# A change to a kernel

A Trainium2 kernel in raw Bass. Each change is traced through the code before it is run; then its result is given, and at the end why.

## The inputs

The reference program's inputs, by name, type and shape:

~~~text
L0_attn_x: float32 [4, 1024, 512]
L0_attn_Wq: float32 [512, 512]
L0_attn_Wk: float32 [512, 512]
L0_attn_Wv: float32 [512, 512]
L0_attn_Wo: float32 [512, 512]
L0_attn_rms_w: float32 [512]
L0_ffn_W_syn: float32 [2048, 512]
L0_ffn_b_syn: float32 [2048]
L0_ffn_W_out: float32 [512, 2048]
L0_ffn_b_out: float32 [512]
L0_ffn_gamma: float32 [512]
L0_ffn_beta: float32 [512]
~~~

## The kernel

This version passes the check below. Parts that the changes do not touch are left out, as marked.

~~~python
from contextlib import ExitStack
import concourse.bass as bass
from concourse import mybir
F32 = mybir.dt.float32
F16 = mybir.dt.float16
BF16 = mybir.dt.bfloat16
I32 = mybir.dt.int32
ALU = mybir.AluOpType
ACT = mybir.ActivationFunctionType
AX = mybir.AxisListType
P = 128
E = 512
H, DH = 16, 32
HG = H // 4
N = 2048
# ... lines 16 to 19 left out
CHUNKS = 8
RING = 5
XS = 256.0
# ... lines 23 to 34 left out
def build(nc, x, Wq, Wk, Wv, Wo, rms_w, W_syn, b_syn, W_out, b_out, gamma, beta,
          t_rot, t_dmask, t_qdec, t_kdec, t_rc, t_keep, t_ident, t_iota, out):
    ctx = ExitStack()
    with ctx:
# ... lines 39 to 48 left out
        rot = sb("rot", [P, CHUNKS, 3, 8], F32)
        dmask = sb("dmask", [P, H, P], F32)
# ... lines 51 to 54 left out
        ident = sb("ident", [P, P], F32)
# ... lines 56 to 62 left out
        boutx = sb("boutx", [P, E], F32)
        gam = sb("gam", [P, E], F32)
        bet = sb("bet", [P, E], F32)
# ... lines 66 to 122 left out
        syn_thr, out_thr = (pc[:, 21:22], pc[:, 22:23]), (pc[:, 46:47], pc[:, 47:48])
        bs16 = cand[:, 1, 0:N // P]
# ... lines 125 to 128 left out
        out_in = [area1[:, 3 * N:4 * N], area1[:, 3 * N:4 * N], syn_in[0], syn_in[1]]
# ... lines 130 to 133 left out
        out_t = [slot4, hl[:, 0, :], slot4, hl[:, 1, :]]
        out_other = [signs_b, unused, signs_b, hl[:, 0, :]]
        proj = [pb("proj0"), pb("proj1")]
        sbank = [pb("sbank0"), pb("sbank1"), pb("sbank2")]
        p_av, p_ffn, p_wo = pb("p_av"), pb("p_ffn"), pb("p_wo")
        SCORES = [1, 2, 0, 1]
        flips = {1: [sbank[1], sbank[2], p_av, p_ffn], 3: [sbank[1], sbank[2], p_av, p_ffn]}
        x_flips = [[sbank[1], sbank[2]], [p_av, sbank[0]]]
        rowsums = {"syn": p_wo[:, 8:12], "out": p_wo[:, 16:20]}
# ... lines 143 to 152 stand in the diff
            "aT_ready", "factor_step", "diag_ready", "factors_spread", "an_ready", "ah_ready", "al_ready", "sq_ready", "kv_done", "ss_done", "veR_ready", "rstdR_ready", "wo_done", "att_added",
            "sq_sum", "kvs_ready", "stateD_ready", "state_ready",
            "guess_step", "guess_ready", "sum1", "sum2", "sum3", "nt_step", "w_out", "seg_done", "top_step",
            "fail_ready", "fail_all", "fail_count", "general", "thr_ready", "h_ready", "hi_ready", "lo_ready", "hiT", "loT",
            "ffn_done", "y_ready", "yst", "rD_ready", "yn_ready", "yg_ready", "out_ready", "out_stored", "seed", "passed")}
        block = ctx.enter_context(nc.Block())
        class Tile:
            def __init__(self, i, k):
                self.n = i * 2 + k
                self.par = k % 2
                self.half = i + k // 2
# ... lines 164 to 175 left out
        def stage(i, p, k):
            t = Tile(i, p + k)
            return t if 0 <= t.n < NT else None
        @block.sync
        def _(sp):
            ws = W_syn.rearrange("(b p) d -> p b d", p=P)
            wt = W_out.rearrange("(b p) n -> p b n", p=P)
            def rows(vector, n):
                return vector.rearrange("(a n) -> a n", a=1).broadcast_to([P, n])
            def load(dst, src, name):
# ... lines 186 to 196 stand in the diff
                for dst, src in ((qdec, t_qdec), (kdec, t_kdec), (rc, t_rc), (keep, t_keep), (iota, t_iota)):
                    load(dst, src, "tables_loaded")
            def load_wo():
                load(rmsw, rms_w, "wo_loaded")
                load(wo_in, Wo.rearrange("(b p) n -> p b n", p=P), "wo_loaded")
            def x_transposed(a):
                wait(sp, "xh_ready", a, 1, 1)
                wait(sp, "xl_ready", a, 1, 1)
                wait(sp, "z_done", a, 4, -4)
                sp.dma_start_transpose(xT[:, a.par], xhl.rearrange("p a n -> p (a n)")).then_inc(S["xT_ready"], 16)
            def qk_transposed(b):
                for m, name in enumerate(("qST", "kST")):
                    wait(sp, "qk_lo", b, 2, m + 1)
                    wait(sp, "scores_done", b, 4, 0)
                    sp.dma_start_transpose(qkst[:, m], qks[:, m].rearrange("p h a d -> p (h a d)")).then_inc(S[name], 16)
            def syn_transposed(q, n):
                sp.wait_ge(S["syn_tern"], n)
# ... lines 214 to 233 stand in the diff
                sp.wait_ge(S["synT2"], 16)
                load_x(3)
# ... lines 236 to 242 stand in the diff
                nxt = stage(i, p, 3)
                def high_transposes():
                    wait(sp, "hi_ready", u, 1, 1)
                    wait(sp, "ffn_done", u, 1, 0)
# ... lines 247 to 259 stand in the diff
                if d:
                    wait(sp, "out_ready", d, 1, 1)
                    sp.dma_start(out[d.n * P:(d.n + 1) * P, :], o).then_inc(S["out_stored"], 16)
                if nxt and nxt.n >= 4:
                    wait(sp, "out_ready", nxt, 1, -RING + 1)
                    if nxt.n == 4:
                        sp.wait_ge(S["outT0"], 16)
                    sp.dma_start(slot(xr, nxt), x[nxt.n * P:(nxt.n + 1) * P, :]).then_inc(S[f"x_loaded{nxt.par}"], 16)
# ... lines 268 to 277 stand in the diff
            run_steps(sp, step)
            sp.wait_ge(S["out_stored"], 16 * NT)
        @block.scalar
        def _(act):
            def sums(w, parts):
                for q in parts:
                    act.wait_ge(S[f"{w}_loaded{q}"], 16)
                    n = 4 * (w == "out") + q
                    if w == "out":
                        act.wait_ge(*(S["wo_abs"], 1) if q == 0 else (S["out_abs"], (2, 3, 1).index(q) + 1))
                    else:
                        act.wait_ge(*(S["qkv_abs"], 3) if q == 0 else (S["syn_abs"], 1))
                    nc.scalar.activation(signs_b, (out_in if w == "out" else syn_in)[q], ACT.Abs,
                                         accum_out=pc[:, n:n + 1]).then_inc(S[f"{w}_abs"], 1)
            def sign(w, src, dst, thr):
                act.wait_ge(S[f"{w}_thr"], 1)
                nc.scalar.activation(dst, src, ACT.Sign, bias=thr, scale=BELOW).then_inc(S[f"{w}_sign"], 1)
# ... lines 295 to 304 left out
            def wo_rows():
                act.wait_ge(S["wo_scaled"], KB)
                act.wait_ge(S["syn_flip"], 8)
                nc.scalar.activation(signs_b, wo_in.rearrange("p b n -> p (b n)"), ACT.Abs,
                                     accum_out=pc[:, 57:58]).then_inc(S["wo_abs"], 1)
# ... lines 310 to 324 left out
            def qkv_out(b, m):
# ... lines 326 to 329 left out
                dst = qk[:, b.par, m * E:(m + 1) * E] if m < 2 else v[:, b.par, :]
                nc.scalar.activation(dst, proj[(b.par + m) % 2], ACT.Copy,
                                     scale=QS / (WS * XS)).then_inc(S["qkv_out"], 1)
# ... lines 333 to 354 left out
            def prologue():
                first, second = Tile(0, 0), Tile(0, 1)
                load_qkv()
                normalised(first)
# ... lines 359 to 365 left out
                normalised(second)
                qkv_high(1)
                qkv_high(2)
                x_flat(second)
                qkv_out(first, 0)
                sums("syn", (0,))
                qkv_out(first, 1)
                sums("syn", (2,))
                qkv_out(first, 2)
                qkv_out(second, 0)
                sign("syn", syn_in[1], syn_other[1], syn_thr[1])
                sign("syn", syn_in[1], syn_t[1], syn_thr[0])
                qkv_out(second, 1)
                qk_high(first)
                sign("syn", syn_in[3], syn_other[3], syn_thr[1])
                sign("syn", syn_in[3], syn_t[3], syn_thr[0])
                qkv_out(second, 2)
# ... lines 383 to 385 left out
            def step(act, i, p):
                a, b, t, u, d = (stage(i, p, k) for k in (2, 1, 0, -1, -2))
                tile0 = t and t.n == 0
                def heads_state():
                    wait(act, "state_ready", t, 1, 0)
                    if tile0:
                        act.wait_ge(S["constants"], 6)
# ... lines 393 to 396 left out
                if tile0:
                    heads_state()
                if u:
                    wait(act, "factor_step", u, 3, 1)
                    wait(act, "factors_spread", u, 1, 0)
                    nc.scalar.activation(diag, ident, ACT.Copy, scale=step_up).then_inc(S["diag_ready"], 1)
                if t:
                    wait(act, "guess_ready", t, 1, 1)
# ... lines 405 to 416 stand in the diff
                    if u.n == 0:
                        act.wait_ge(S["outT1"], 16)
                    nc.scalar.activation(hl[:, 0, :], masked, ACT.Copy).then_inc(S["hi_ready"], 1)
                if b and not (b.n < 3):
                    qkv_out(b, 0)
                if t:
                    if not tile0:
# ... lines 424 to 432 stand in the diff
                    normalised(a)
                if t:
                    wait(act, "nt_step", t, 5, 5)
                    nc.scalar.activation(unused, z[:, t.par, :], ACT.Sign, bias=nt2, scale=BELOW,
                                         accum_out=s3).then_inc(S["sum3"], 1)
                if tile0:
                    sums("out", (2, 3, 1))
                    sign("out", out_in[2], out_other[2], out_thr[1])
                    sign("out", out_in[2], out_t[2], out_thr[0])
# ... lines 442 to 448 left out
                if t:
                    wait(act, "av_done", t, 4, 4)
                    wait(act, "al_ready", t, 1, 0)
                    nc.scalar.activation(aT.rearrange("p g c -> p (g c)"), p_av, ACT.Copy).then_inc(S["aT_ready"], 1)
                    wait(act, "ss_done", t, 1, 0)
# ... lines 454 to 466 stand in the diff
        def _(pool):
            nc.gpsimd.memset(mhalf, -0.5).then_inc(S["constants"], 1)
            nc.gpsimd.memset(half, 0.5).then_inc(S["constants"], 1)
            nc.gpsimd.memset(ones, 1.0).then_inc(S["constants"], 1)
            nc.gpsimd.memset(ones16, 1.0).then_inc(S["constants"], 1)
            nc.gpsimd.memset(state, 0.0).then_inc(S["constants"], 1)
            nc.gpsimd.memset(stateD.rearrange("p g c -> p (g c)"), 0.0).then_inc(S["constants"], 1)
            pool.wait_ge(S["constants"], 6)
            def power(dst, src, name):
                nc.gpsimd.tensor_tensor(dst, src, mhalf, ALU.pow).then_inc(S[name], 1)
            def low_half(a):
                wait(pool, "xn_ready", a, 1, 1)
                wait(pool, "xh_ready", a, 1, 1)
                nc.gpsimd.tensor_tensor(xhl[:, 1, :], slot(xn, a), xhl[:, 0, :], ALU.subtract).then_inc(S["xl_ready"], 1)
            def biases(a):
                wait(pool, "xl_ready", a, 1, 1)
                nc.gpsimd.tensor_tensor(slot(xn, a), slot(xn, a), boutx, ALU.add).then_inc(S["xnb_ready"], 1)
                nc.gpsimd.tensor_tensor(slot(xr, a), slot(xr, a), bet, ALU.add).then_inc(S["beta_added"], 1)
            def rotary(b):
                wait(pool, "qkv_out", b, 3, 2)
                wait(pool, "inter_done", b, 1, 0)
                trig = rot[:, b.n % CHUNKS]
# ... lines 489 to 498 left out
                nc.gpsimd.tensor_tensor(q4[:, :, :, 0:8], q4[:, :, :, 0:8], r4, ALU.add).then_inc(S["rot_step"], 1)
            def qk_low(b):
                for m in range(2):
                    wait(pool, "qk_hi", b, 2, m + 1)
                    nc.gpsimd.tensor_tensor(qks[:, m, :, 2 - m, :],
                                            qk[:, b.par, m * E:(m + 1) * E].rearrange("p (h d) -> p h d", h=H),
                                            qks[:, m, :, 0, :], ALU.subtract).then_inc(S["qk_lo"], 1)
            def prologue():
                first, second = Tile(0, 0), Tile(0, 1)
                for a in (first, second):
# ... lines 509 to 517 stand in the diff
                rotary(first)
                qk_low(first)
                pool.wait_ge(S["wo_loaded"], 2 * 16)
# ... lines 521 to 528 stand in the diff
                    wait(pool, "veR_ready", u, 1, 1)
                    nc.gpsimd.tensor_tensor(rstdR, veR, mhalf, ALU.pow).then_inc(S["rstdR_ready"], 1)
                if t:
                    wait(pool, "qkv_out", t, 3, 3)
                    wait(pool, "kv_done", t, 1, 0)
                    if t.n == 0:
                        pool.wait_ge(S["tables_loaded"], 5 * 16)
# ... lines 536 to 539 left out
                    wait(pool, "state_ready", t, 1, 0)
                    ch = t.n % CHUNKS
                    k = rc[:, ch, :]
                    nc.gpsimd.tensor_tensor(kvs.rearrange("p (g e) -> p g e", g=HG), state.rearrange("p (g e) -> p g e", g=HG),
                                            k.unsqueeze(2).to_broadcast([P, HG, DH]), ALU.mult).then_inc(S["kvs_ready"], 1)
# ... lines 545 to 550 stand in the diff
                    if u.n == 0:
                        pool.wait_ge(S["outT3"], 16)
                    nc.gpsimd.tensor_tensor(hl[:, 1, :], masked, hl[:, 0, :], ALU.subtract).then_inc(S["lo_ready"], 1)
                if u:
                    wait(pool, "ah_ready", u, 1, 1)
                    nc.gpsimd.tensor_tensor(ahl[:, 1], aT, ahl[:, 0], ALU.subtract).then_inc(S["al_ready"], 1)
                if a:
                    low_half(a)
                if d:
                    wait(pool, "yst", d, 4, 3)
                    nc.gpsimd.tensor_tensor(rD, veD, mhalf, ALU.pow).then_inc(S["rD_ready"], 1)
                if a:
# ... lines 563 to 568 stand in the diff
                    wait(pool, "sq_sum", t, 2, 1)
                    nc.gpsimd.tensor_tensor(sq[:, 0, :], sq[:, 0, :], sq[:, 1, :], ALU.add).then_inc(S["sq_sum"], 1)
                if d:
                    wait(pool, "yn_ready", d, 1, 1)
                    nc.gpsimd.tensor_tensor(y, y, gam, ALU.mult).then_inc(S["yg_ready"], 1)
                if d:
                    wait(pool, "yg_ready", d, 1, 1)
# ... lines 576 to 581 stand in the diff
            run_steps(pool, step)
        @block.tensor
        def _(pe):
            after = {(1, 0): ("qkv_out", 2), (1, 1): ("qkv_out", 3), (0, 3): ("qkv_out", 6), (0, 4): ("qkv_out", 5),
                     (1, 3): ("z_out", 4), (1, 4): ("z_out", 3)}
            def row_flipped(k):
                if k < 3:
                    pe.wait_ge(S["qkv_abs"], k + 1)
                else:
                    pe.wait_ge(*(S["bsyn_max"], 1) if k == 3 else (S["wo_abs"], 1))
                c0 = 24 + k if k < 3 else (40, 57)[k - 3]
                at = k % 4 * P
                nc.tensor.transpose(p_ffn[0:1, at:at + P], pc[:, c0:c0 + 1], ident).then_inc(S["row_ready"], 1)
            def row_spread(k):
                pe.wait_ge(S["row_top"], k + 1)
                spread = p_wo[:, k:k + 1] if k < 4 else p_ffn[:, 0:1]
                nc.tensor.matmul(spread, ones[0:1, :], tops[0:1, k:k + 1], start=True,
                                 stop=True).then_inc(S["row_all"], 1)
            def sums_spread(w):
                if w == "syn":
                    pe.wait_ge(S["syn_abs"], 2)
                    pe.wait_ge(S["syn_absv"], 2)
                else:
                    pe.wait_ge(S["out_abs"], 4)
                c0 = 0 if w == "syn" else 4
# ... lines 607 to 625 left out
            def projection(b, n, between=None):
                wait(pe, "xT_ready", b, 16, 16)
                if b.n < 2 and (b.n, n) in after:
                    pe.wait_ge(S[after[b.n, n][0]], after[b.n, n][1])
                elif n < 2:
                    wait(pe, "z_out", b, 4, n - 1)
                elif n < 5:
                    wait(pe, "qkv_out", b, 3, n - 1)
                else:
                    wait(pe, "z_out", b, 4, n - 4)
                if n < 3:
                    halves = ((0, 0), (1, 0), (0, 1)) if b.n == 0 else ((0, 0), (0, 1), (1, 0))
                    terms = [(k, l, w) for l, w in halves for k in range(KB)] if b.n == 0 else [
                        (k, l, w) for k in range(KB) for l, w in halves]
                    pairs = [(k + KB * l, wqkv[:, w, k, n * E:(n + 1) * E]) for k, l, w in terms]
                else:
                    pairs = [(k, wsynT[:, 4 * (n - 3):4 * (n - 2), k % KB, :]) for k in range(2 * KB)]
                if b.n == 0 and n < 3:
                    pe.wait_ge(S[f"qkv_whi{n}"], 1)
                elif b.n == 0:
                    if n in (3, 5):
                        pe.wait_ge(S[f"synT{n - 3}"], 16)
                    else:
                        pe.wait_ge(S["syn_flat1" if n == 4 else "syn_flat3"], 4)
                bank = proj[(b.par + n) % 2]
                for m, (k, w) in enumerate(pairs):
                    if b.n == 0 and n < 3 and m == 2 * KB:
                        if between:
                            between()
                        pe.wait_ge(S["qkv_wlo"], n + 1)
                    last = nc.tensor.matmul(bank, xT[:, b.par, k, :], w, start=m == 0, stop=m == len(pairs) - 1)
                last.then_inc(S["qkv_done" if n < 3 else "z_done"], 1)
            def q_transposed(t):
                wait(pe, "rot_step", t, 4, 4)
                wait(pe, "veR_ready", t, 1, 0)
                for g in range(HG):
                    last = nc.tensor.transpose(sbank[0][:, g * P:(g + 1) * P],
                                               qk[:, t.par, g * P:(g + 1) * P], ident)
                last.then_inc(S["qT_done"], 1)
            def prologue():
                first, second = Tile(0, 0), Tile(0, 1)
                pe.wait_ge(S["ident_loaded"], 16)
                pe.wait_ge(S["constants"], 6)
                pe.wait_ge(S["ident16_ready"], 1)
                x_flipped(first)
                row_flipped(0)
                row_spread(0)
                row_flipped(1)
                row_spread(1)
                def third_row():
                    row_flipped(2)
                    row_spread(2)
                projection(first, 0, third_row)
# ... lines 679 to 689 stand in the diff
                projection(first, 3)
                syn_flipped(3)
                projection(first, 4)
                projection(first, 5)
                pe.wait_ge(S["syn_flat3"], 4)
                row_flipped(4)
                projection(first, 6)
                row_spread(4)
            def step(pe, i, p):
# ... lines 699 to 723 left out
                def failures():
                    wait(pe, "fail_ready", u, 1, 1)
                    if u.n == 0:
                        pe.wait_ge(S["out_thr"], 1)
# ... lines 728 to 742 left out
                            wait(pe, "loT", d, 16, 16)
                        last = nc.tensor.matmul(p_ffn, hT[:, k, :], woutT[:, k % NB, :], start=k == 0,
                                                stop=k == 2 * NB - 1)
                    last.then_inc(S["ffn_done"], 1)
                if d and not (d.n >= NT - 2):
# ... lines 748 to 764 stand in the diff
                    wait(pe, "sq_ready", t, 1, 0)
                    for g in range(HG):
                        last = nc.tensor.matmul(p_av[:, g * P:(g + 1) * P], stateD[:, g, :], qTd[:, g, :],
                                                start=g == 0, stop=False, skip_group_check=True)
                    last.then_inc(S["inter_done"], 1)
# ... lines 770 to 774 left out
                if u:
                    wait(pe, "ah_ready", u, 1, 1)
                    if u.n == 0:
                        pe.wait_ge(S["wo_low"], 1)
# ... lines 779 to 784 left out
                if b:
                    projection(b, 3)
# ... lines 787 to 790 left out
                if b:
                    projection(b, 4)
# ... lines 793 to 795 left out
                if b:
                    projection(b, 5)
# ... lines 798 to 802 left out
                        last = nc.tensor.matmul(sbank[2][32 * j:32 * j + 32, g * DH:(g + 1) * DH],
                                                qk[:, t.par, E + h * DH:E + (h + 1) * DH],
                                                vd[:, h * DH:(h + 1) * DH], start=True, stop=True)
                    last.then_inc(S["kv_done"], 1)
                if t and t.n == 0:
# ... lines 808 to 813 stand in the diff
                    nc.tensor.matmul(sbank[0][:, 0:1], sq[:, 0, :], ones[:, 0:1], start=True, stop=True).then_inc(S["ss_done"], 1)
                    if t.n == NT - 1:
                        network(Tile(NT // 2 - 1, 0))
            prologue()
            run_steps(pe, step)
        @block.vector
        def _(dve):
            done = [0]
            def then(ins):
                done[0] += 1
                ins.then_inc(S["seed"], 1)
                dve.wait_ge(S["seed"], done[0])
            def pow2(dst, src):
                then(nc.vector.tensor_scalar(dst.bitcast(I32), src.bitcast(I32), 0x7F800000, None, ALU.bitwise_and))
# ... lines 828 to 837 stand in the diff
                nc.vector.tensor_reduce(tops[0:1, k:k + 1], p_ffn[0:1, at:at + P], AX.X,
                                        ALU.max).then_inc(S["row_top"], 1)
            def qkv_factor(m):
                dve.wait_ge(S["row_all"], m + 1)
                bound, pow_, scale = pc[:, 27 + m:28 + m], pc[:, 33 + m:34 + m], pc[:, 36 + m:37 + m]
# ... lines 843 to 846 left out
            def qkv_weights():
                row_topped(0)
# ... lines 849 to 852 left out
                row_topped(1)
                qkv_low(0)
                qkv_factor(1)
                biases()
                row_topped(2)
                qkv_factor(2)
                qkv_low(1)
                qkv_low(2)
# ... lines 861 to 871 stand in the diff
                pow2(pc[:, 60:61], pc[:, 59:60])
                then(nc.vector.reciprocal(pc[:, 58:59], pc[:, 60:61]))
                then(nc.vector.tensor_scalar(wo_back, pc[:, 60:61], 1.0 / (AS * WS), None, ALU.mult))
                nc.vector.tensor_scalar(pc[:, 58:59], pc[:, 58:59], WS, None, ALU.mult).then_inc(S["wo_factor"], 1)
            def qkv_low(m):
                dve.wait_ge(S[f"qkv_whi{m}"], 1)
                dve.wait_ge(S["qkv_scale"], m + 1)
                nc.vector.scalar_tensor_tensor(wqkv[:, 1, :, m * E:(m + 1) * E], qkv_in[:, m], pc[:, 36 + m:37 + m],
# ... lines 880 to 887 stand in the diff
                nc.vector.tensor_tensor(pc[:, 40:41], pc[:, 40:41], pc[:, 42:43], ALU.max).then_inc(S["bsyn_max"], 1)
            def mean_abs(w, c1, scale, thr):
                dve.wait_ge(S[f"{w}_sum"], 1)
                then(nc.vector.reduce_sum(pc[:, c1:c1 + 1], rowsums[w], AX.X))
                then(nc.vector.tensor_scalar(scale, pc[:, c1:c1 + 1], 1.0 / (N * E), None, ALU.mult))
                then(nc.vector.tensor_scalar(thr[0], scale, 1e-8, 0.5, ALU.add, ALU.mult))
                nc.vector.tensor_scalar(thr[1], thr[0], -1.0, None, ALU.mult).then_inc(S[f"{w}_thr"], 1)
                dve.wait_ge(S[f"{w}_thr"], 1)
            def syn_weights():
                mean_abs("syn", 16, scale_syn, syn_thr)
                ternary("syn", syn_in[0], syn_t[0], syn_other[0], syn_thr)
                dve.wait_ge(S["syn_tern"], 1)
                ternary("syn", syn_in[2], syn_t[2], syn_other[2], syn_thr)
# ... lines 901 to 904 left out
                dve.wait_ge(S["rows_loaded"], 2 * 16)
                dve.wait_ge(S["row_all"], 4)
                then(nc.vector.scalar_tensor_tensor(pc[:, 42:43], scale_syn, float(E), p_wo[:, 3:4], ALU.mult, ALU.add))
# ... lines 908 to 911 left out
                then(nc.vector.scalar_tensor_tensor(gs, scale_syn, 0.5 / XS, pc[:, 44:45], ALU.mult, ALU.mult))
                then(nc.vector.tensor_scalar(gb, gb, pc[:, 44:45], None, ALU.mult))
            def row_stats(a):
                dve.wait_ge(S[f"x_loaded{a.par}"], a.half * 16 + 16)
                nc.vector.bn_stats(st6[:, 0, :], slot(xr, a)).then_inc(S["ln_stat"], 1)
                wait(dve, "ln_stat", a, 3, 1)
                nc.vector.bn_aggr(mv, st6[:, 0:1, :]).then_inc(S["ln_stat"], 1)
                wait(dve, "ln_stat", a, 3, 2)
                nc.vector.tensor_scalar(ve, mv[:, 1:2], LN_EPS, 1.0 / (XS * XS), ALU.add, ALU.mult).then_inc(S["ln_stat"], 1)
# ... lines 921 to 923 left out
            def z_chunk(b, n):
# ... lines 925 to 927 left out
                nc.vector.scalar_tensor_tensor(z[:, b.par, n * 512:(n + 1) * 512], proj[(b.par + 3 + n) % 2], gs,
                                               gb[:, n * 512:(n + 1) * 512], ALU.mult, ALU.add).then_inc(S["z_out"], 1)
# ... lines 930 to 934 left out
            def prologue():
                first, second = Tile(0, 0), Tile(0, 1)
                row_stats(first)
                dve.wait_ge(S["ident_loaded"], 16)
                nc.vector.tensor_copy(ident16, ident).then_inc(S["ident16_ready"], 1)
                row_shift(first)
                row_stats(second)
# ... lines 942 to 945 left out
                wait(dve, "xh_ready", first, 1, 1)
                row_shift(second)
                qkv_weights()
                syn_weights()
                dve.wait_ge(S["tables_loaded"], 5 * 16)
                q_decayed(first)
                for n in range(4):
                    z_chunk(first, n)
                    wait(dve, "z_out", first, 4, n + 1)
                    then(nc.vector.bn_stats(seed6[:, n, :], z[:, 0, n * 512:(n + 1) * 512]))
                    if n == 2:
                        row_topped(4)
                then(nc.vector.bn_aggr(pc[:, 50:52], seed6))
                nc.vector.tensor_scalar(pc[:, 52:53], pc[:, 51:52], 1e-30, None, ALU.max).then_inc(S["spread"], 1)
                dve.wait_ge(S["spread_root"], 1)
# ... lines 961 to 963 left out
                nc.vector.scalar_tensor_tensor(nt0, pc[:, 55:56], -1.2816, pc[:, 56:57], ALU.mult,
                                               ALU.add).then_inc(S["guess_ready"], 1)
            def wo_high():
                dve.wait_ge(S["wo_factor"], 1)
                nc.vector.tensor_scalar(wo[:, 0], wo_in, pc[:, 58:59], None, ALU.mult).then_inc(S["wo_high"], 1)
            def wo_low():
                dve.wait_ge(S["wo_high"], 1)
                dve.wait_ge(S["wo_factor"], 1)
                nc.vector.scalar_tensor_tensor(wo[:, 1], wo_in, pc[:, 58:59], wo[:, 0], ALU.mult,
                                               ALU.subtract).then_inc(S["wo_low"], 1)
            def step(dve, i, p):
                a, b, t, u, d = (stage(i, p, k) for k in (2, 1, 0, -1, -2))
                def probs(g):
# ... lines 977 to 979 left out
                    nc.vector.scalar_tensor_tensor(Pr[:, g % 2].rearrange("p j c -> p (j c)"), sbank[SCORES[g]], ppp,
                                                   dmask[:, 4 * g:4 * g + 4, :].rearrange("p j c -> p (j c)"),
                                                   ALU.mult, ALU.mult).then_inc(S["P_ready"], 1)
                def attention_added(u):
# ... lines 984 to 986 left out
                    nc.vector.scalar_tensor_tensor(slot(xr, u), p_wo, att_factor, slot(xr, u), ALU.mult,
                                                   ALU.add).then_inc(S["att_added"], 1)
# ... lines 989 to 997 left out
                def attention_normalised(u):
                    wait(dve, "factors_spread", u, 1, 1)
                    wait(dve, "aT_ready", u, 1, 1)
                    spread = p_wo[:, P:2 * P].unsqueeze(1).to_broadcast([P, HG, P])
                    nc.vector.scalar_tensor_tensor(aT, spread, AS, aT, ALU.mult, ALU.mult).then_inc(S["an_ready"], 1)
# ... lines 1003 to 1012 left out
                if u:
# ... lines 1014 to 1017 left out
                    nc.vector.scalar_tensor_tensor(state, sbank[2][:, 0:P], kp, kvs, ALU.mult, ALU.add).then_inc(S["state_ready"], 1)
                    wait(dve, "ss_done", u, 1, 1)
                    nc.vector.tensor_scalar(veR, sbank[0][:, 0:1], 1.0 / E, LN_EPS, ALU.mult, ALU.add).then_inc(S["veR_ready"], 1)
# ... lines 1021 to 1036 left out
                        nc.vector.tensor_copy(val, fb8[:, TOPK % 8 - 1:TOPK % 8]).then_inc(S["general"], 1)
                    with dve.Else():
                        dve.sem_inc(S["general"], FB)
                    dve.wait_ge(S["general"], u.n * FB + FB)
                    nc.vector.tensor_scalar(thr, val, 0.0, None, ALU.max).then_inc(S["thr_ready"], 1)
                    nc.vector.tensor_scalar(vq, val, -0.25, None, ALU.mult).then_inc(S["guess_step"], 1)
# ... lines 1043 to 1050 stand in the diff
                if t and t.n > 0:
                    q_decayed(t)
                if a:
                    row_stats(a)
                if t:
                    wait(dve, "guess_ready", t, 1, 1)
                    nc.vector.tensor_scalar(pre, nt0, off, None, ALU.subtract).then_inc(S["nt_step"], 1)
                    if t.n == 0:
                        wo_factor()
                        wo_high()
                    wait(dve, "sum1", t, 1, 1)
                    wait(dve, "nt_step", t, 5, 1)
                    nc.vector.tensor_scalar(nt1, s1, ndh, pre, ALU.mult, ALU.add).then_inc(S["nt_step"], 1)
                if a:
                    row_shift(a)
                if t and t.n == 0:
                    wo_low()
                if u:
                    if u.n >= NT - 2:
                        wait(dve, "hi_ready", u, 1, 1)
                        wait(dve, "loT", u, 16, 0)
                        nc.vector.tensor_tensor(hl[:, 1, :], masked, hl[:, 0, :], ALU.subtract).then_inc(S["lo_ready"], 1)
                if d:
                    wait(dve, "ffn_done", d, 1, 1)
# ... lines 1075 to 1081 stand in the diff
                if u:
                    attention_normalised(u)
                if d:
                    wait(dve, "yst", d, 4, 1)
                    nc.vector.bn_aggr(mvD, st6[:, 1:2, :]).then_inc(S["yst"], 1)
                    wait(dve, "yst", d, 4, 2)
                    nc.vector.tensor_scalar(veD, mvD[:, 1:2], LN_EPS * XS * XS, None, ALU.add).then_inc(S["yst"], 1)
                if t:
                    wait(dve, "nt_step", t, 5, 2)
                    nc.vector.tensor_scalar(pre, nt1, off, None, ALU.subtract).then_inc(S["nt_step"], 1)
                    wait(dve, "sum2", t, 1, 1)
                    wait(dve, "nt_step", t, 5, 3)
                    nc.vector.tensor_scalar(nt2, s2, ndh, pre, ALU.mult, ALU.add).then_inc(S["nt_step"], 1)
# ... lines 1095 to 1101 left out
                tile0 = t and t.n == 0
                if t:
                    below()
                if tile0:
                    dve.wait_ge(S["dmask_loaded"], 16)
                if t:
# ... lines 1108 to 1115 stand in the diff
                if b:
                    z_chunk(b, 0)
                if t:
                    probs(2)
                    probs(3)
# ... lines 1121 to 1133 left out
                if tile0:
                    mean_abs("out", 18, scale_out, out_thr)
                    then(nc.vector.scalar_tensor_tensor(so, scale_out, 0.5 * XS / 16384.0, pc[:, 43:44], ALU.mult,
                                                        ALU.mult))
                    z_chunk(b, 3)
                    ternary("out", out_in[3], out_t[3], out_other[3], out_thr)
                if t:
                    wait(dve, "sum3", t, 1, 1)
                    nc.vector.tensor_scalar(rank, s3, -0.5, TOPK - N / 2, ALU.mult, ALU.add).then_inc(S["top_step"], 1)
# ... lines 1143 to 1152 left out
                    wait(dve, "top_step", t, 12, 9)
                    nc.vector.scalar_tensor_tensor(sel, iota, rank, top, ALU.is_equal, ALU.mult,
                                                   accum_out=val).then_inc(S["top_step"], 1)
                    wait(dve, "top_step", t, 12, 10)
                    nc.vector.tensor_scalar(pre, val, 0.0, None, ALU.is_le).then_inc(S["top_step"], 1)
# ... lines 1158 to 1165 stand in the diff
        "L0_ffn_b_syn", "L0_ffn_W_out", "L0_ffn_b_out", "L0_ffn_gamma", "L0_ffn_beta"]
def tables():
    import numpy as np
    f = np.float32
    freq = (f(1.0 / 1024.0) ** np.linspace(0.0, 1.0, DH // 4, dtype=f)).astype(f)
    theta = (np.arange(CHUNKS * P, dtype=f)[:, None] * freq[None, :]).astype(f).astype(np.float64)
    cos, sin = np.cos(theta), np.sin(theta)
    rot = np.stack([cos, sin, -sin], 1).reshape(CHUNKS, P, 3, 8).transpose(1, 0, 2, 3)
# ... lines 1174 to 1178 left out
    dmask = np.where(diff[:, None, :] >= 0, r[None, :, None] ** np.maximum(diff, 0)[:, None, :], 0.0)
# ... lines 1180 to 1185 left out
    return {k: np.ascontiguousarray(a, dtype=f) for k, a in dict(
        t_rot=rot, t_dmask=dmask, t_qdec=qdec, t_kdec=kdec, t_rc=rc, t_keep=keep, t_ident=np.eye(P),
# ... lines 1188 to 1210 left out
~~~

## The check

Each version is built for the chip and then run in the instruction-level simulator with its race detector on. The run must end, and the outputs must be finite and agree with the reference within bounds. A version can fail by a data race, a semaphore race, a deadlock, NaN or inf, wrong values, a read of memory that it has not written, or a refusal by the build. The simulator fills memory that was never written with NaN and refuses most reads of bytes that still belong to an earlier tile.

## Change 1, to the kernel above

~~~diff
--- before.py
+++ after.py
@@ -143,10 +143,10 @@
         S = {k: sem(k) for k in (
             *(f"{w}_loaded{q}" for w in ("syn", "out") for q in range(4)), *(f"qkv_loaded{m}" for m in range(3)),
             "synT0", "synT2", "syn_flip", "syn_flat1", "syn_flat3", "x_flip", *(f"outT{q}" for q in range(4)),
-            "ident_loaded", "ident16_ready", "rot_loaded", "b_loaded", "rows_loaded", "tables_loaded", "dmask_loaded", "wo_loaded", "constants", "stack_zero",
+            "ident_loaded", "ident16_ready", "rot_loaded", "b_loaded", "bb_loaded", "rows_loaded", "tables_loaded", "dmask_loaded", "wo_loaded", "constants", "stack_zero",
             "qkv_abs", "row_ready", "row_top", "row_all", "qkv_scale", "qkv_whi0", "qkv_whi1", "qkv_whi2", "qkv_wlo",
             "bsyn_max", "bout_ready", "syn_abs", "syn_absv", "syn_sum", "syn_thr", "syn_sign", "syn_tern",
-            "out_abs", "out_sum", "out_thr", "out_sign", "out_tern", "wo_scaled", "wo_abs", "wo_factor", "wo_high", "wo_low", "spread", "spread_root",
+            "out_abs", "out_sum", "out_thr", "out_sign", "out_tern", "out_tern3", "wo_scaled", "wo_abs", "wo_factor", "wo_high", "wo_low", "spread", "spread_root",
             "x_loaded0", "x_loaded1", "ln_stat", "r256_ready", "nm_ready", "xn_ready", "xh_ready", "xl_ready", "xT_ready",
             "qkv_done", "z_done", "qkv_out", "z_out", "rot_step", "vd_ready", "beta_added", "xnb_ready",
             "qT_done", "qTd_ready", "qk_hi", "qk_lo", "qST", "kST", "scores_done", "P_ready", "inter_done", "av_done",
@@ -186,11 +186,6 @@
                 sp.dma_start(dst, src).then_inc(S[name], 16)
             def load_x(n):
                 load(xr[:, n, :], x[n * P:(n + 1) * P, :], f"x_loaded{n % 2}")
-            def load_biases():
-                load(rot, t_rot, "rot_loaded")
-                load(boutx, rows(b_out, E), "b_loaded")
-                load(bet, rows(beta, E), "b_loaded")
-                load(bs16, b_syn.rearrange("(p a) -> p a", p=P), "b_loaded")
             def load_tables():
                 load(gb, rows(b_syn, N), "rows_loaded")
                 load(gam, rows(gamma, E), "rows_loaded")
@@ -214,20 +209,22 @@
                 sp.dma_start_transpose(wsynT[:, 4 * q:4 * q + 4].rearrange("p b k t -> p (b k) t"),
                                        syn_t[q]).then_inc(S[f"synT{q}"], 16)
             def prologue():
+                load(ident, t_ident, "ident_loaded")
                 load_x(0)
                 load_x(1)
-                load(ident, t_ident, "ident_loaded")
-                load_biases()
-                sp.wait_ge(S["ln_stat"], 1)
-                load_x(2)
+                load(bs16, b_syn.rearrange("(p a) -> p a", p=P), "b_loaded")
+                load(rot, t_rot, "rot_loaded")
                 sp.wait_ge(S["syn_loaded3"], 16)
                 load_tables()
+                load(boutx, rows(b_out, E), "bb_loaded")
+                load(bet, rows(beta, E), "bb_loaded")
                 load_wo()
+                load_x(2)
+                load(out_in[0], wt[:, 0, :], "out_loaded0")
+                load(dmask, t_dmask, "dmask_loaded")
                 syn_transposed(0, 1)
                 syn_transposed(2, 2)
                 qk_transposed(Tile(0, 0))
-                load(dmask, t_dmask, "dmask_loaded")
-                load(out_in[0], wt[:, 0, :], "out_loaded0")
                 load(out_in[2], wt[:, 2, :], "out_loaded2")
                 sp.wait_ge(S["syn_sign"], 2)
                 load(out_in[3], wt[:, 3, :], "out_loaded3")
@@ -236,7 +233,7 @@
                 sp.wait_ge(S["out_abs"], 1)
                 load(out_in[1], wt[:, 1, :], "out_loaded1")
             def out_transpose(q, n):
-                sp.wait_ge(S["out_tern"], n)
+                sp.wait_ge(S["out_tern3" if q == 3 else "out_tern"], n)
                 sp.dma_start_transpose(woutT[:, :, q * P:(q + 1) * P], out_t[q]).then_inc(S[f"outT{q}"], 16)
             def step(sp, i, p):
                 a, b, u, d = stage(i, p, 2), stage(i, p, 1), stage(i, p, -1), stage(i, p, -2)
@@ -247,13 +244,12 @@
                     if u.n == 0:
                         sp.wait_ge(S["out_sign"], 6)
                     sp.dma_start_transpose(hT[:, 0:NB, :], hl[:, 0, :]).then_inc(S["hiT"], 16)
-                if u and not (u.n == 0):
+                if u:
                     high_transposes()
+                    if u.n == 0:
+                        out_transpose(0, 3)
                 if a:
                     x_transposed(a)
-                if u and u.n == 0:
-                    high_transposes()
-                    out_transpose(0, 4)
                 if u:
                     wait(sp, "lo_ready", u, 1, 1)
                     sp.dma_start_transpose(hT[:, NB:2 * NB, :], hl[:, 1, :]).then_inc(S["loT"], 16)
@@ -268,10 +264,10 @@
                 if b and b.n == 1:
                     sp.wait_ge(S["out_sign"], 2)
                     out_transpose(3, 1)
+                    out_transpose(2, 1)
                     sp.wait_ge(S["out_sign"], 4)
                     load(out_in[0], wt[:, 0, :], "out_loaded0")
-                    out_transpose(2, 2)
-                    out_transpose(1, 3)
+                    out_transpose(1, 2)
                 if b:
                     qk_transposed(b)
             prologue()
@@ -405,12 +401,8 @@
                     wait(act, "z_out", t, 4, 4)
                     wait(act, "av_done", t, 4, 0)
                     if t.n == 1:
-                        act.wait_ge(S["out_tern"], 3)
+                        act.wait_ge(S["out_tern"], 2)
                     nc.scalar.activation(unused, z[:, t.par, :], ACT.Sign, bias=nt0, accum_out=s1).then_inc(S["sum1"], 1)
-                if t and t.n == 1:
-                    act.wait_ge(S["out_loaded0"], 32)
-                    act.wait_ge(S["out_tern"], 2)
-                    sign("out", out_in[0], out_other[0], out_thr[1])
                 if u:
                     wait(act, "h_ready", u, 1, 1)
                     wait(act, "hiT", u, 16, 0)
@@ -424,9 +416,6 @@
                         heads_state()
                     wait(act, "nt_step", t, 5, 2)
                     nc.scalar.activation(unused, z[:, t.par, :], ACT.Sign, bias=nt1, accum_out=s2).then_inc(S["sum2"], 1)
-                if t and t.n == 1:
-                    act.wait_ge(S["outT2"], 16)
-                    sign("out", out_in[0], out_t[0], out_thr[0])
                 if u:
                     attention_high(u)
                 if a:
@@ -454,13 +443,18 @@
                     nc.scalar.activation(sq.rearrange("p g c -> p (g c)"), p_av, ACT.Square).then_inc(S["sq_ready"], 1)
                 if tile0:
                     sign("out", out_in[1], out_other[1], out_thr[1])
-                    act.wait_ge(S["out_tern"], 1)
+                    act.wait_ge(S["out_tern3"], 1)
                     sign("out", out_in[1], out_t[1], out_thr[0])
                 if b:
                     qk_high(b)
                 if tile0:
                     qkv_out(Tile(1, 0), 0)
                     qkv_out(Tile(1, 0), 1)
+                    act.wait_ge(S["out_loaded0"], 32)
+                    act.wait_ge(S["out_tern"], 1)
+                    sign("out", out_in[0], out_other[0], out_thr[1])
+                    act.wait_ge(S["outT2"], 16)
+                    sign("out", out_in[0], out_t[0], out_thr[0])
             prologue()
             run_steps(act, step)
         @block.gpsimd
@@ -509,9 +503,6 @@
                     wait(pool, "ln_stat", a, 3, 3)
                     power(r256, ve, "r256_ready")
                     low_half(a)
-                pool.wait_ge(S["bout_ready"], 1)
-                biases(first)
-                biases(second)
                 pool.wait_ge(S["qkv_wlo"], 3)
                 nc.gpsimd.memset(qks[:, :, :, 3, :], 0.0).then_inc(S["stack_zero"], 1)
                 pool.wait_ge(S["rot_loaded"], 16)
@@ -521,8 +512,16 @@
                 for k in range(KB):
                     nc.gpsimd.tensor_scalar(wo_in[:, k, :], wo_in[:, k, :], rmsw[:, k:k + 1], 1.0, ALU.mult,
                                             ALU.mult).then_inc(S["wo_scaled"], 1)
+                pool.wait_ge(S["bb_loaded"], 2 * 16)
+                nc.gpsimd.tensor_scalar(boutx, boutx, XS, 1.0, ALU.mult, ALU.mult).then_inc(S["bout_ready"], 1)
+                pool.wait_ge(S["bout_ready"], 1)
+                biases(first)
+                biases(second)
                 pool.wait_ge(S["spread"], 1)
                 nc.gpsimd.tensor_tensor(pc[:, 55:56], pc[:, 52:53], half, ALU.pow).then_inc(S["spread_root"], 1)
+            def ternary_of_signs(q, n):
+                pool.wait_ge(S["out_sign"], 2 * n)
+                nc.gpsimd.tensor_tensor(out_t[q], out_t[q], out_other[q], ALU.add).then_inc(S["out_tern"], 1)
             def step(pool, i, p):
                 a, b, t, u, d = (stage(i, p, k) for k in (2, 1, 0, -1, -2))
                 if u:
@@ -545,6 +544,8 @@
                 if a:
                     wait(pool, "ln_stat", a, 3, 3)
                     power(r256, ve, "r256_ready")
+                if u and u.n == 0:
+                    ternary_of_signs(0, 3)
                 if u and not (u.n >= NT - 2):
                     wait(pool, "hi_ready", u, 1, 1)
                     wait(pool, "loT", u, 16, 0)
@@ -563,6 +564,8 @@
                     biases(a)
                 if b:
                     rotary(b)
+                if t and t.n == 0:
+                    ternary_of_signs(2, 1)
                 if t:
                     wait(pool, "sq_ready", t, 1, 1)
                     nc.gpsimd.tensor_tensor(sq[:, 0:2, :], sq[:, 0:2, :], sq[:, 2:4, :], ALU.add).then_inc(S["sq_sum"], 1)
@@ -576,6 +579,8 @@
                     wait(pool, "att_added", d, 1, 1)
                     wait(pool, "out_stored", d, 16, 0)
                     nc.gpsimd.tensor_tensor(o, y, slot(xr, d), ALU.add).then_inc(S["out_ready"], 1)
+                if t and t.n == 0:
+                    ternary_of_signs(1, 2)
                 if b:
                     qk_low(b)
             prologue()
@@ -679,11 +684,11 @@
                 x_flipped(second)
                 projection(first, 1)
                 row_flipped(3)
-                row_spread(3)
                 projection(first, 2)
                 projection(second, 0)
                 sums_spread("syn")
                 projection(second, 1)
+                row_spread(3)
                 syn_flipped(1)
                 projection(second, 2)
                 q_transposed(first)
@@ -748,17 +753,15 @@
                     network(d, failures)
                 elif u:
                     failures()
-                if t and t.n > 1:
+                if t and t.n > 0:
                     q_transposed(t)
                 if b and b.n > 1:
-                    for n in range(3):
+                    for n in range(2 if b.n == 2 else 0, 3):
                         projection(b, n)
                         if n == (2 if b.n == 2 else 0):
                             factors_spread()
                 elif u:
                     factors_spread()
-                if t and t.n == 1:
-                    q_transposed(t)
                 if t:
                     wait(pe, "qTd_ready", t, 1, 1)
                     wait(pe, "stateD_ready", t, 4, 4)
@@ -808,6 +811,9 @@
                     sums_spread("out")
                 if b:
                     projection(b, 6)
+                if t and t.n == 0:
+                    projection(Tile(1, 0), 0)
+                    projection(Tile(1, 0), 1)
                 if t:
                     wait(pe, "sq_sum", t, 2, 2)
                     wait(pe, "P_ready", t, 4, 3)
@@ -828,10 +834,7 @@
             def ternary(w, src, dst, scratch, thr):
                 then(nc.vector.tensor_scalar(scratch, src, thr[0], 2.0, ALU.is_gt, ALU.mult))
                 then(nc.vector.tensor_scalar(dst, src, thr[1], 2.0, ALU.is_lt, ALU.mult))
-                nc.vector.tensor_tensor(dst, scratch, dst, ALU.subtract).then_inc(S[f"{w}_tern"], 1)
-            def ternary_of_signs(w, dst, other, n):
-                dve.wait_ge(S[f"{w}_sign"], n)
-                nc.vector.tensor_tensor(dst, dst, other, ALU.add).then_inc(S[f"{w}_tern"], 1)
+                nc.vector.tensor_tensor(dst, scratch, dst, ALU.subtract).then_inc(S["syn_tern" if w == "syn" else "out_tern3"], 1)
             def row_topped(k):
                 dve.wait_ge(S["row_ready"], k + 1)
                 at = k % 4 * P
@@ -861,11 +864,11 @@
                 then(nc.vector.tensor_tensor(ppp, pc[:, 33:34], pc[:, 34:35], ALU.mult))
                 then(nc.vector.tensor_tensor(ppp, ppp, pc[:, 35:36], ALU.mult))
                 then(nc.vector.tensor_scalar(ppp, ppp, QS ** -3, None, ALU.mult))
-                row_topped(3)
                 for q in (1, 3):
                     dve.wait_ge(S[f"syn_loaded{q}"], 16)
                     nc.vector.reduce_sum(pc[:, q:q + 1], syn_in[q], AX.X,
                                          apply_absolute_value=True).then_inc(S["syn_absv"], 1)
+                row_topped(3)
             def wo_factor():
                 dve.wait_ge(S["row_all"], 5)
                 then(nc.vector.tensor_scalar(pc[:, 59:60], p_ffn[:, 0:1], 1e-30, None, ALU.max))
@@ -880,8 +883,7 @@
                                                wqkv[:, 0, :, m * E:(m + 1) * E], ALU.mult,
                                                ALU.subtract).then_inc(S["qkv_wlo"], 1)
             def biases():
-                dve.wait_ge(S["b_loaded"], 3 * 16)
-                nc.vector.tensor_scalar(boutx, boutx, XS, None, ALU.mult).then_inc(S["bout_ready"], 1)
+                dve.wait_ge(S["b_loaded"], 16)
                 then(nc.vector.tensor_reduce(pc[:, 40:41], bs16, AX.X, ALU.max))
                 then(nc.vector.tensor_reduce(pc[:, 42:43], bs16, AX.X, ALU.min))
                 then(nc.vector.tensor_scalar(pc[:, 42:43], pc[:, 42:43], -1.0, None, ALU.mult))
@@ -1043,8 +1045,6 @@
                     wait(dve, "guess_step", u, 1, 1)
                     nc.vector.scalar_tensor_tensor(nt0, nt0, 0.75, vq, ALU.mult, ALU.add).then_inc(S["guess_ready"], 1)
                     factors(u)
-                    if u.n == 0:
-                        ternary_of_signs("out", out_t[1], out_other[1], 4)
                     wait(dve, "thr_ready", u, 1, 1)
                     nc.vector.scalar_tensor_tensor(masked, z[:, u.par, :], thr, z[:, u.par, :], ALU.is_ge,
                                                    ALU.mult).then_inc(S["h_ready"], 1)
@@ -1075,7 +1075,7 @@
                     wait(dve, "xnb_ready", d, 1, 1)
                     wait(dve, "out_ready", d, 1, 0)
                     if d.n == 0:
-                        dve.wait_ge(S["out_tern"], 4)
+                        dve.wait_ge(S["out_tern"], 3)
                     nc.vector.scalar_tensor_tensor(y, p_ffn, so, slot(xn, d), ALU.mult, ALU.add).then_inc(S["y_ready"], 1)
                     wait(dve, "y_ready", d, 1, 1)
                     nc.vector.bn_stats(st6[:, 1, :], y).then_inc(S["yst"], 1)
@@ -1108,8 +1108,6 @@
                     probs(0)
                     probs(1)
                     segments(0)
-                    if t.n == 1:
-                        ternary_of_signs("out", out_t[0], out_other[0], 6)
                 if d:
                     wait(dve, "rD_ready", d, 1, 1)
                     nc.vector.tensor_scalar(mrD, mvD[:, 0:1], rD, -1.0, ALU.mult, ALU.mult).then_inc(S["yst"], 1)
@@ -1158,8 +1156,6 @@
                     nc.vector.tensor_scalar(s1, m8, val, None, ALU.is_gt).then_inc(S["top_step"], 1)
                     wait(dve, "top_step", t, 12, 12)
                     nc.vector.tensor_scalar(fail, pre, s1, None, ALU.max).then_inc(S["fail_ready"], 1)
-                if tile0:
-                    ternary_of_signs("out", out_t[2], out_other[2], 2)
             prologue()
             run_steps(dve, step)
 _INS = ["L0_attn_x", "L0_attn_Wq", "L0_attn_Wk", "L0_attn_Wv", "L0_attn_Wo", "L0_attn_rms_w", "L0_ffn_W_syn",
~~~

### Trace

1. The diff, in order.
- Semaphores `bb_loaded` and `out_tern3` are added.
- SP prologue: `load_biases` is split (`bs16` on `b_loaded`, `boutx`/`bet` on `bb_loaded`). `load_x(2)` moves past the `syn_loaded3` wait and loses `sp.wait_ge(S["ln_stat"], 1)`. `out_in[0]` and `dmask` are loaded earlier.
- SP steps: `out_transpose` 3 counts `out_tern3`; the others become 2→1, 1→2, 0→3. `high_transposes` always precedes `x_transposed`.
- ACT: the two signs of `out_in[0]` move from step 1 to the end of step 0; thresholds change.
- Pool: `boutx` scaling, late `biases`, and three `ternary_of_signs`.
- PE: `row_spread(3)` moves behind `projection(second, 1)`; projections 0 and 1 of tile 2 move into step 0; `q_transposed` of tile 1 moves earlier.
- DVE: `row_topped(3)` moves behind the two `syn_absv` sums; the out ternaries leave; the `y` wait drops from 4 to 3.

2. Bias loads. Who writes each byte before its first read? `bs16` rises on `b_loaded` to 16, and DVE `biases` waits 16. `boutx` and `bet` rise on `bb_loaded` to 32, and Pool waits `2 * 16` before scaling. Pool then waits `bout_ready` 1 before `biases(first)`, so the write by other Q7 cores is covered too. Pool's `tensor_scalar` with `XS, 1.0` is the form already used on `wo_in`, with SBUF operands. Closed.

3. `load_x(2)` shares `x_loaded0` with `load_x(0)`. Can DVE's first `row_stats`, waiting 16, be met by mixed increments? The Trainium skill on DMA states that two DMAs in flight on one semaphore can fill each other's count. The removed `ln_stat` wait used to order them. Now only `sp.wait_ge(S["syn_loaded3"], 16)` stands before it. The issue point of the `syn_loaded3` load is in omitted lines, so whether it follows `ln_stat` cannot be settled. This stays a possible fault and does not carry the verdict.

4. Out ternary counting. Step 0 on ACT gives `out_sign` 2 for quarter 2 and 4 for quarter 1, the last after `out_tern3` 1; the end of the step gives 5 and 6. Pool gives `out_tern` 1 (waits 2), 2 (waits 4), and in step 1, 3 (waits 6). All three increments come from one engine, in that order.
- `signs_b`: ACT's sign 5 overwrites it after `out_tern` 1. Closed.
- `slot4`: ACT's sign 6 follows `outT2` 16. The load of x tile 4 waits `outT0`. Closed.
- `unused`: the step 1 `sum1` sign waits `out_tern` 2, after Pool has read it. Closed.
- `hl[:, 0, :]`: DVE's scratch for quarter 3 is released by `out_tern3`, and `hi_ready` waits `outT1`. Closed.

5. Does step 0 or 1 deadlock? SP waits `out_sign` 2, `out_tern3` 1, `out_tern` 1, `out_sign` 4, then `out_tern` 2. ACT reaches sign 4 with only `out_tern3` from DVE; DVE reaches it after `out_sum`, which PE posts before projection 6. ACT's later wait for tile 2's projections needs PE. PE's tile 2 projection 0 waits `z_out` 4·2−1 = 7 and projection 1 waits 8, which is `z_chunk(b, 3)`, before DVE's ternary. `xT_ready` 48 comes from `x_transposed(a)` early in SP's step. No cycle appears in the printed lines.
In step 1 the chain is `outT1`, hi, `hiT`, `out_tern` 3, `outT0`; every producer was issued earlier. PE's loop for `b.n == 2` starts at n = 2 and waits `qkv_out` 7, given in step 0. Closed.

6. PE tile 2 projections, banks. Projection 0 writes `proj[0]`, last read by chunk 2 of tile 1 (`(1+3+2) % 2 = 0`), covered by `z_out` 7. Projection 1 writes `proj[1]`, last read by chunk 3, covered by 8. Closed. `q_transposed(1)` writes `sbank[0]` after `veR_ready` 1, which follows DVE's read of `sbank[0][:, 0:1]`. Closed.

7. `row_spread(3)` in the prologue. It waits `row_top` 4 and writes `p_wo[:, 3:4]`. The new PE order is: `projection(second, 0)`, `sums_spread("syn")`, `projection(second, 1)`, `row_spread(3)`. The syn sums live in `rowsums["syn"] = p_wo[:, 8:12]`, the same bank. DVE's new order is: two `syn_absv` sums, `row_topped(3)` (giving `row_top` 4), then `syn_weights`, whose `mean_abs` waits `syn_sum` and runs `reduce_sum(..., rowsums[w])` on that bank.

8. Is that DVE read ordered against PE's write into `p_wo`? PE's write needs `row_top` 4, which DVE posts before the read. DVE's read needs `syn_sum`, named for the sums that PE issues before `row_spread(3)`. Neither wait orders the two. Between them PE runs only `projection(second, 1)`: it waits `xT_ready` and `qkv_out` 3. Count 3 is `qkv_out(first, 2)`, which ACT issues before any `sign("syn", ...)` that waits `syn_thr`. So no path leads from the end of `mean_abs`' read to PE's write. The reverse path is missing too: DVE waits `row_all` 4 only later, after both ternaries.

9. In the old order the bank was safe. `row_spread(3)` preceded `sums_spread`, so `syn_sum` came after the last PE write to `p_wo` there, and each earlier spread waited a `row_top` posted after DVE's previous `p_wo` read. Do disjoint columns save the new order? The Trainium skill's PSUM page says a TensorE write and a VectorE access to one bank and quadrant collide even on disjoint columns. Both accesses span all 128 partitions. Omitted lines of `sums_spread` could hold a wait, but one on the `mean_abs` read is not shown.

10. `row_flipped(3)` and `row_topped(3)` share `p_ffn`; `row_flipped(3)` follows `row_spread(2)`, hence `row_topped(2)`. `row_flipped(4)` comes after `row_spread(3)`, hence after `row_topped(3)`. Closed.

11. Weighing: the unordered `p_wo` accesses of steps 7 to 9 rest on printed lines and stand on every schedule as a missing order. The `x_loaded0` sharing of step 3 is possible and would come earlier, but depends on omitted lines. The remainder closes. The forecast is a data race: a PSUM bank conflict on `p_wo` between PE's `row_spread(3)` and DVE's `reduce_sum` of the syn sums.

Verdict before the run: it fails with a data race (chance of passing: 24 in 100).

### Result

The version failed with a data race.

~~~text
PsumBankConflict: PSUM bank conflict (core 0): DVE READ(p_wo) and the earlier PE WRITE(p_wo) both use PSUM bank 7, partitions 0-31, and nothing orders them: the earlier instruction is PE instruction #85 and engine DVE is only synchronized with PE instructions through #72.
Prior Instruction I-3828 :  PE Matmult wait:S[row_top]>=4 out=[dt.float32@p_wo_set+3:[[512, 128], [1, 1]]] in=[dt.float32@c_set+46:[[64, 1], [1, 1]], dt.float32@ones_set:[[128, 1], [1, 128]]] start_tensor_calc=True stop_tensor_calc=True tile_size=(32, 128) tile_position=(0, 0)  update:S[row_all]++1
Current Instruction I-10773 : DVE TensorReduce wait:S[syn_sum]>=1 out=[dt.float32@pc_set+16:[[64, 128], [1, 1]]] in=[dt.float32@p_wo_set+8:[[512, 128], [1, 4]]] op=AluOpType.add axis=AxisListType.X  update:S[seed]++1
~~~

## Trying a fix

Steps 7 to 9 found this: PE's `row_spread(3)`, instruction #85 waiting `row_top` 4, writes `p_wo`, bank 7. DVE's `mean_abs` read waits only `syn_sum` 1, synchronized through PE #72. The write must precede the sums; placing it before `sums_spread("syn")` needs no extra wait.

~~~diff
--- before.py
+++ after.py
@@ -687,7 +687,7 @@
                 projection(first, 2)
                 projection(second, 0)
+                row_spread(3)
                 sums_spread("syn")
                 projection(second, 1)
-                row_spread(3)
                 syn_flipped(1)
                 projection(second, 2)
~~~

The count `syn_sum` now follows `row_spread(3)` in PE order, so the `mean_abs` read is covered. DVE posts `row_top` 4 after the two `syn_absv` sums without needing `syn_sum`, and `row_flipped(3)` still comes earlier, so no cycle appears. The remaining risk is a hidden second fault: `load_x(2)` shares `x_loaded0` without the former `ln_stat` wait, and its order rests on left-out lines, as do parts of the ternary moves. Chance of passing: 77 in 100.

The patched version passed the check.

The run confirms that the patch cures the race: `syn_sum` now covers the spread too. It does not prove the left-out lines, and the patched version was not run on a chip. The patch gives up part of the move: the sums and `projection(second, 1)` now stand behind the `row_top` wait. Moving `sums_spread("syn")` behind `row_spread(3)` instead would keep the spread's late place, untested. The forecast's "must precede" is too strict: a wait on PE before the spread for a count posted after the `mean_abs` read, such as `syn_thr` 1, would also order the two.

## Why change 1 failed

The deciding rule comes from the skill page on PSUM and from the message: two engines may not touch one bank and quadrant unordered, even on disjoint columns. Before the change, PE's program order protected these lines, since the spread preceded the sums that DVE waits for. Where the two overlap in time, the skill page reports a `PSUM_COLLISION` error and wrong read data on trn2 (not run here).

The trace in hindsight. The forecast before the change was run was right; steps 7 to 9 decided it.

One step is false. Step 5: "ACT reaches sign 4 with only `out_tern3` from DVE". Each `sign` also waits `out_thr` 1, which DVE posts in `mean_abs`; it comes before that ternary, so the finding of no cycle stands. Step 1 is too broad in "the out ternaries leave": the ternary of quarter 3 stays on DVE, as step 5 uses it.

Step 3's doubt rested on left-out lines. The patched version keeps that order of `load_x(2)` without the `ln_stat` wait, so it is not a fault to the simulator; that settles nothing about the chip. Step 9 allowed for a hidden wait in `sums_spread`; the message shows none that orders the pair.

To carry over. When a matmul into a shared PSUM bank is moved behind other work on PE, check every other engine's access to that bank and quadrant, disjoint columns included. Either the matmul waits until that access has finished, or the access waits for the matmul or for a later matmul on PE.
